# A change to a kernel

A Trainium2 kernel in raw Bass. Each change is traced through the code before it is run; then its result is given, and at the end why.

## The inputs

From the reference program:

~~~python
kernel_name = 'mk_cond_seq_d4_seqx_r4_17e415'
~~~

The reference program's inputs, by name, type and shape:

~~~text
x: float32 [32, 256, 256]
cond_1024: float32 [32, 256]
mask_BxSxSx11_ik0: int32 [32, 256, 256, 11]
L0_cond_W_mod: float32 [256, 1536]
L0_cond_b_mod: float32 [1536]
L0_cond_W_qkv: float32 [256, 3072]
L0_cond_W_out: float32 [1024, 256]
L0_cond_b_out: float32 [256]
L0_cond_W1: float32 [256, 1024]
L0_cond_b1: float32 [1024]
L0_cond_W2: float32 [1024, 256]
L0_cond_b2: float32 [256]
L1_cond_W_self: float32 [256, 512]
L1_cond_b_self: float32 [256]
L1_cond_w_bias: float32 [11]
L1_cond_b_bias: float32 []
L1_cond_Wq: float32 [2, 256, 256]
L1_cond_bq: float32 [2, 256]
L1_cond_Wk: float32 [2, 256, 256]
L1_cond_bk: float32 [2, 256]
L1_cond_Wout: float32 [2, 16, 16, 256]
L1_cond_bout: float32 [2, 256]
L2_cond_norm_g: float32 [256]
L2_cond_norm_b: float32 [256]
L2_cond_Wq: float32 [256, 256]
L2_cond_bq: float32 [256]
L2_cond_Wk: float32 [256, 256]
L2_cond_bk: float32 [256]
L2_cond_Wv: float32 [256, 256]
L2_cond_bv: float32 [256]
L2_cond_emb_W: float32 [256, 512]
L2_cond_emb_b: float32 [512]
L2_cond_sn_g: float32 [256]
L2_cond_sn_b: float32 [256]
L2_cond_out_W: float32 [256, 256]
L2_cond_out_b: float32 [256]
L3_cond_norm1_w: float32 [256]
L3_cond_film1_w: float32 [256, 512]
L3_cond_film1_b: float32 [512]
L3_cond_q_w: float32 [256, 256]
L3_cond_q_b: float32 [256]
L3_cond_k_w: float32 [256, 256]
L3_cond_k_b: float32 [256]
L3_cond_v_w: float32 [256, 256]
L3_cond_v_b: float32 [256]
L3_cond_proj_w: float32 [256, 256]
L3_cond_proj_b: float32 [256]
L3_cond_norm2_w: float32 [256]
L3_cond_film2_w: float32 [256, 512]
L3_cond_film2_b: float32 [512]
L3_cond_mlp_w1: float32 [256, 1024]
L3_cond_mlp_b1: float32 [1024]
L3_cond_mlp_w2: float32 [1024, 256]
L3_cond_mlp_b2: float32 [256]
~~~

## The kernel

This version passes the check below. Parts that the changes do not touch are left out, as marked.

~~~python
from contextlib import ExitStack
import concourse.bass as bass
from concourse import mybir
F32 = mybir.dt.float32
F32R = mybir.dt.float32r
I32 = mybir.dt.int32
ALU = mybir.AluOpType
ACT = mybir.ActivationFunctionType
AX = mybir.AxisListType
P = 128
BATCH, TOK, DIM = 32, 256, 256
TT = TOK // P
DC = DIM // P
HEADS, DH = 16, 64
INNER = HEADS * DH
GROUPS, GH = 4, 4
PAIRS = HEADS // 2
# ... lines 18 to 61 left out
           ("w_lv", 2, DIM), ("w_lo", 2, DIM), ("w_q3", 2, DIM), ("w_k3", 2, DIM), ("w_v3", 2, DIM), ("w_p3", 2, DIM),
           ("w1_3", 2, MLP), ("w2_3", FC, DIM))
SMALL_LOADS = 6
SETUP_DVE = 7
# ... lines 66 to 79 stand in the diff
            return ctx.enter_context(nc.sbuf_tensor(name, shape, dt))
        def sem(name):
            return ctx.enter_context(nc.semaphore(name))
        w = {n: sb("w_" + n, [P, k, c]) for n, k, c in WEIGHTS}
# ... lines 84 to 97 left out
        at, m = 0, {}
# ... lines 99 to 114 left out
        qk = sb("qk", [P, 3, 3, TOK], F32R)
# ... lines 116 to 120 left out
        probs_t = sb("probs_t", [P, 2, 2, TT, TOK], F32R)
        o_t = sb("o_t", [P, INNER // P, TOK])
# ... lines 123 to 135 left out
        x_back = sb("x_back", [P, TT, DIM])
# ... lines 137 to 156 left out
        def tile_b(k):
            return tmp_back[:, k, :].rearrange("p (a b) -> p a b", a=2)
# ... lines 159 to 163 left out
        ps_o = ctx.enter_context(nc.psum_tensor("ps_o", [P, 512], F32))
# ... lines 165 to 188 left out
        probs_turned, probs_high, probs_copied = sem("probs_turned"), sem("probs_high"), sem("probs_copied")
        weighted = sem("weighted")
        sum_inverted, probs_normal = sem("sum_inverted"), sem("probs_normal")
        o_low, o_copied = sem("o_low"), sem("o_copied")
        pe_mid, act_mid, dve_mid, pool_mid = (sem(n) for n in ("pe_mid", "act_mid", "dve_mid", "pool_mid"))
        pe_back, act_back, dve_back, pool_back = (sem(n) for n in ("pe_back", "act_back", "dve_back", "pool_back"))
        def step_at(steps, name, b):
            return b * len(steps) + steps.index(name) + 2
        def proj_at(kind, k, i):
# ... lines 198 to 203 stand in the diff
            with eng.Fori(2, BATCH - 1) as i:
                body(i, True, True, True, True)
            body(BATCH - 1, True, True, True, False)
# ... lines 207 to 258 left out
        def _(pe):
            mm = nc.tensor.matmul
# ... lines 261 to 305 left out
            def prelude(i):
                pe.wait_ge(za_ready, i + 1)
                if later(i):
                    pe.wait_ge(proj_copied, i * NPROJ)
                turn(ps_p[:].rearrange("p (a b) -> p a b", a=2), za).then_inc(za_turned, 1)
            def proj(kind, k, i):
# ... lines 312 to 317 left out
                if kind == "qk":
                    for c in range(2):
                        for kk in range(DC):
                            last = mm(bank_p[:, c, :], w["wqkv"][:, kk, c * INNER + k * P:c * INNER + k * P + P],
# ... lines 322 to 325 left out
            def scores(hd, i):
                pe.wait_ge(proj_copied, proj_at("qk", hd // 2, i))
                h = qk[:, hd % 3]
                for tt in range(TT):
                    cut = slice(tt * P, tt * P + P)
                    mm(ps_s[:, tt * TOK:(tt + 1) * TOK], h[0:DH, 0, cut], h[0:DH, 1, :], start=True, stop=False)
                    last = mm(ps_s[:, tt * TOK:(tt + 1) * TOK], h[:, 0, cut], h[:, 2, :], start=False, stop=True)
                last.then_inc(scored, 1)
            def turn_probs(hd, i):
                pe.wait_ge(probs_normal, i * HEADS + hd + 1)
# ... lines 336 to 358 stand in the diff
                    pe.wait_ge(dve_mid, D("z0"))
                    return turn(mid(1), tile(5))
                def up(j):
                    def run():
                        pe.wait_ge(act_mid, A("norm_h0") if j == 0 else A(f"gelu{j - 1}"))
                        return to_features(mid(0), h_mid, w["w1"], first=j * 256)
                    return run
                def down(j):
                    def run():
                        pe.wait_ge(act_mid, A(f"gelu{j}"))
                        return down_part(mid(1), g_mid[:, j % 2], w["w2"], j)
                    return run
                def x2_t():
# ... lines 372 to 379 left out
                def gat_kvw():
# ... lines 381 to 386 left out
                def gat_k():
# ... lines 388 to 395 left out
                    def run():
                        pe.wait_ge(dve_mid, D("vbd") if d == 0 else D("kbd"))
                        return to_features(mid(1 - d), tile(2), w["w_gq"], first=d * DIM)
                    return run
                def gat_s(d):
                    def run():
                        if d == 0:
                            pe.wait_ge(act_mid, A("gat_qc1"))
                        else:
                            pe.wait_ge(dve_mid, D("gat_m0"))
                        for tt in range(TT):
                            for c in range(DC):
                                last = mm(ps_m[:, tt, c * 160:(c + 1) * 160], tile(3 + d)[:, c, tt * P:tt * P + P],
                                          kbd[:, d, c, :], start=True, stop=True)
                        return last
                    return run
                def gat_e(d, tt, bank, free):
                    def run():
                        pe.wait_ge(act_mid, A(f"gat_exp{d}"))
                        free()
                        for k in range(GROUPS):
                            last = nc.tensor.transpose(ps_m[0:GAT_ROWS, bank, k * P:(k + 1) * P],
                                                       e[d][:, tt * 320 + k * GAT_ROWS:tt * 320 + (k + 1) * GAT_ROWS], ident)
                        return last
                    return run
                def gat_o(d):
                    def run():
                        pe.wait_ge(act_mid, A(f"gat_ec{d}1"))
                        for tt in range(TT):
                            for k in range(GROUPS):
                                last = mm(mid(d)[:, tt, k * 64:(k + 1) * 64], e_t[0:GAT_ROWS, tt, k * P:(k + 1) * P],
                                          vbd[0:GAT_ROWS, d, k * 64:(k + 1) * 64], start=True, stop=True)
                        return last
                    return run
                return {"attn_proj": attn_proj, "norm_t0": norm_t0, "up0": up(0), "up1": up(1), "up2": up(2), "up3": up(3),
# ... lines 431 to 433 left out
                        "gat_e00": gat_e(0, 0, 0, lambda: pe.wait_ge(dve_mid, D("gat_m1"))),
                        "gat_e01": gat_e(0, 1, 1, lambda: None),
                        "gat_e10": gat_e(1, 0, 1, lambda: pe.wait_ge(act_mid, A("gat_ec01"))),
                        "gat_e11": gat_e(1, 1, 0, lambda: pe.wait_ge(dve_mid, D("gat_n0"))),
                        "gat_o0": gat_o(0), "gat_o1": gat_o(1)}
            def back_steps(b):
# ... lines 440 to 442 left out
                    def run():
                        pe.wait_ge(dve_back, D(f"z{n}"))
                        return turn(back(0), tile_b(4))
                    return run
                def lin_q():
                    pe.wait_ge(act_back, A("norm_h1"))
                    return to_tokens(back(1), h_back, w["w_lq"])
                def lin_k():
                    return to_features(back(0), h_back, w["w_lk"])
                def lin_v():
                    pe.wait_ge(dve_back, D("lin_qb"))
                    return to_tokens(back(1), h_back, w["w_lv"])
                def lin_k_t():
# ... lines 456 to 460 left out
                def lin_q_t():
                    pe.wait_ge(dve_back, D("lin_vb"))
                    return turn(back(1), tile_b(0))
                def lin_ctx():
# ... lines 465 to 470 left out
                def lin_y():
# ... lines 472 to 478 left out
                def lin_out():
                    pe.wait_ge(dve_back, D("silu2"))
                    return to_tokens(back(1), tile_b(2), w["w_lo"])
                def q3():
                    pe.wait_ge(act_back, A("norm_h3"))
                    return to_features(back(1), h_back, w["w_q3"])
                def k3():
                    return to_features(back(0), h_back, w["w_k3"])
                def v3():
                    pe.wait_ge(act_back, A("q3_c"))
                    return to_tokens(back(1), h_back, w["w_v3"])
                def s3():
# ... lines 491 to 496 left out
                def p3_t():
                    pe.wait_ge(dve_back, D("p3_n"))
                    return turn(back(1), tile_b(3))
                def o3():
# ... lines 501 to 506 left out
                def proj3():
# ... lines 508 to 510 left out
                    def run():
                        pe.wait_ge(act_back, A("norm_h4") if j == 0 else A(f"gelu3_{j - 1}"))
                        return to_features(back(1), h_back, w["w1_3"], first=j * 256)
                    return run
                def down(j):
                    def run():
                        pe.wait_ge(act_back, A(f"gelu3_{j}"))
                        return down_part(back(0), g_back[:, j % 2], w["w2_3"], j)
                    return run
                return {"norm_t1": norm_t(1), "lin_q": lin_q, "lin_k": lin_k, "lin_v": lin_v, "lin_k_t": lin_k_t,
                        "lin_q_t": lin_q_t, "lin_ctx": lin_ctx, "lin_y": lin_y, "norm_t2": norm_t(2), "lin_out": lin_out,
                        "norm_t3": norm_t(3), "q3": q3, "k3": k3, "v3": v3, "s3": s3, "p3_t": p3_t, "o3": o3, "proj3": proj3,
                        "norm_t4": norm_t(4), "up3_0": up(0), "up3_1": up(1), "up3_2": up(2), "up3_3": up(3),
                        "down3_0": down(0), "down3_1": down(1), "down3_2": down(2), "down3": down(3)}
            def body(i, front, middle, rear, pre):
# ... lines 526 to 543 stand in the diff
                        turn_probs(hd, i)
                        if hd + 1 < HEADS:
# ... lines 546 to 564 stand in the diff
            go = nc.scalar.activation
            act.wait_ge(small_in, 16 * SMALL_LOADS)
            go(silu_cond[:, :, 0:BATCH], ha[:, :, 0:BATCH], ACT.Tanh, scale=0.5).then_inc(setup_act, 1)
            go(qs_cols[:, 0, :], cols[:, COLS["bq_a"][0]:COLS["bq_a"][0] + DC], ACT.Copy, scale=GAT_D ** -0.5)
            go(qs_cols[:, 1, :], cols[:, COLS["bq_b"][0]:COLS["bq_b"][0] + DC], ACT.Copy, scale=GAT_D ** -0.5).then_inc(act_mid, 1)
            go(qs_cols[:, 2, :], cols[:, COLS["q_b3"][0]:COLS["q_b3"][0] + DC], ACT.Copy, scale=DIM ** -0.5).then_inc(act_back, 1)
# ... lines 571 to 573 left out
            go(w["wqkv"][:, :, 0:INNER], w["wqkv"][:, :, 0:INNER], ACT.Copy, scale=DH ** -0.5).then_inc(wq_scaled, 1)
            def affine(dst, src, scale_cols, shift_cols):
                for c in range(DC):
                    last = go(dst[:, c, :], src[:, c, :], ACT.Identity, bias=shift_cols[:, c:c + 1], scale=scale_cols[:, c:c + 1])
                return last
            def prelude(i):
                act.wait_ge(za_turned, i + 1)
                act.wait_ge(cols_a_ready, i + 1)
                affine(ha, ps_p[:].rearrange("p (a b) -> p a b", a=2), cols_a[:, 0], cols_a[:, 1]).then_inc(ha_ready, 1)
            def copy_proj(kind, k, i):
                act.wait_ge(projected, proj_at(kind, k, i))
                bank_p = ps_p[:].rearrange("p (a b) -> p a b", a=2)
                if kind == "qk":
                    for hd in (2 * k, 2 * k + 1):
                        r = hd % 2 * DH
                        go(qk[0:DH, hd % 3, 0:2, :], bank_p[r:r + DH], ACT.Copy)
                        last = go(qk[DH:, hd % 3, 2, :], bank_p[r:r + DH, 1, :], ACT.Copy)
                else:
                    for kt in range(TT):
                        last = go(v[:, k % 2, kt, :, 0, :], bank_p[:, kt].rearrange("p (h d) -> p h d", d=DH), ACT.Copy)
                last.then_inc(proj_high, 1)
            def exps(hd, i):
                act.wait_ge(max_ready, i * HEADS + hd + 1)
                for tt in range(TT):
                    last = go(probs[:, hd % 2, tt, :], ps_s[:, tt * TOK:(tt + 1) * TOK], ACT.Exp,
                              bias=neg_max[:, hd % 2, tt:tt + 1], accum_out=row_sum[:, hd % 2, tt:tt + 1])
                last.then_inc(probs_ready, 1)
# ... lines 601 to 611 stand in the diff
                def norm_h0():
                    act.wait_ge(pe_mid, PE("norm_t0"))
                    act.wait_ge(dve_mid, D("cols0"))
                    affine(h_mid, mid(1), cols_mid[:, 0], cols_mid[:, 1]).then_inc(act_mid, 1)
                def gelu(j):
                    def run():
                        act.wait_ge(pe_mid, PE(f"up{j}"))
                        for c in range(2):
                            last = go(g_mid[:, j % 2, c, :], mid(0)[:, c, :], ACT.Gelu, bias=col("b1", 2 * j + c))
                        last.then_inc(act_mid, 1)
                    return run
                def x2_c():
                    act.wait_ge(pe_mid, PE("x2_t"))
                    go(tile(0), mid(0), ACT.Copy).then_inc(act_mid, 1)
# ... lines 626 to 631 left out
                    def run():
                        act.wait_ge(pe_mid, PE(f"gat_q{d}"))
                        for c in range(DC):
                            last = go(tile(3 + d)[:, c, :], mid(1 - d)[:, c, :], ACT.Identity, bias=qs_cols[:, d, c:c + 1],
                                      scale=GAT_D ** -0.5)
                        last.then_inc(act_mid, 1)
                    return run
                def gat_exp(d):
                    def run():
                        act.wait_ge(dve_mid, D(f"gat_sub{d}"))
                        go(e[d], e[d], ACT.Exp).then_inc(act_mid, 1)
                    return run
                def gat_ec(d, tt, bank):
                    def run():
                        act.wait_ge(pe_mid, PE(f"gat_e{d}{tt}"))
                        go(e_t[0:GAT_ROWS, tt, :], ps_m[0:GAT_ROWS, bank, :], ACT.Copy).then_inc(act_mid, 1)
# ... lines 648 to 651 left out
            def back_steps(b):
# ... lines 653 to 655 left out
                    def run():
                        act.wait_ge(pe_back, PE(f"norm_t{n}"))
                        if n == 1:
                            act.wait_ge(dve_back, D("cols2"))
                            s, o = COLS["norm_g"][0], COLS["norm_b"][0]
                            affine(h_back, back(0), cols[:, s:s + DC], cols[:, o:o + DC]).then_inc(act_back, 1)
                        else:
                            affine(h_back, back(0), cols_back[:, n - 2, 0], cols_back[:, n - 2, 1]).then_inc(act_back, 1)
                    return run
                def norm_h2():
                    norm_h(2)()
                    act.wait_ge(act_back, step_at(ACT_BACK, "norm_h2", b))
                    go(tile_b(1), h_back[:], ACT.Tanh, scale=0.5).then_inc(act_back, 1)
                def lin_qexp():
                    act.wait_ge(dve_back, D("lin_qsub"))
                    go(tile_b(0), tile_b(0), ACT.Exp).then_inc(act_back, 1)
# ... lines 672 to 677 left out
                def copy(dst, k, step):
                    def run():
                        act.wait_ge(pe_back, PE(step))
                        go(dst, back(k), ACT.Copy).then_inc(act_back, 1)
                    return run
                def q3_c():
                    act.wait_ge(pe_back, PE("q3"))
# ... lines 685 to 687 left out
                def k3_c():
                    act.wait_ge(pe_back, PE("k3"))
# ... lines 690 to 692 left out
                def o3_c():
                    act.wait_ge(pe_back, PE("o3"))
# ... lines 695 to 697 left out
                def exp3():
                    act.wait_ge(dve_back, D("max3"))
                    for tt in range(TT):
                        last = go(tile_b(3)[:, tt, :], back(0)[:, tt, :], ACT.Exp, bias=small_back[:, 3, tt:tt + 1],
                                  accum_out=small_back[:, 4, tt:tt + 1])
                    last.then_inc(act_back, 1)
                def gelu(j):
                    def run():
                        act.wait_ge(pe_back, PE(f"up3_{j}"))
                        for c in range(2):
                            last = go(g_back[:, j % 2, c, :], back(1)[:, c, :], ACT.Gelu, bias=col("b1_3", 2 * j + c))
                        last.then_inc(act_back, 1)
                    return run
                return {"norm_t1": norm_h(1), "lin_q": lin_qexp, "lin_k": lin_kexp, "lin_k_t": copy(tile_b(3), 0, "lin_k_t"),
                        "lin_q_t": copy(tile_b(4), 1, "lin_q_t"), "norm_t2": norm_h2, "norm_t3": norm_h(3), "q3": q3_c, "k3": k3_c,
                        "s3": exp3, "p3_t": copy(tile_b(4), 1, "p3_t"), "o3": o3_c, "norm_t4": norm_h(4),
                        "up3_0": gelu(0), "up3_1": gelu(1), "up3_2": gelu(2), "up3_3": gelu(3)}
# ... lines 715 to 750 stand in the diff
            V = nc.vector
            tt_ = V.tensor_tensor
            dve.wait_ge(setup_act, 1)
# ... lines 754 to 759 left out
            tt_(setup_rows[:, 0:DIM], ps_o[0:BATCH, 0:DIM], srow["mod_g"][0:BATCH], ALU.add)
            tt_(setup_rows[:, DIM:2 * DIM], ps_o[0:BATCH, DIM:2 * DIM], srow["mod_m"][0:BATCH], ALU.add)
# ... lines 762 to 789 left out
            tt_(gat_row[:], srow["bout_a"], srow["bout_b"], ALU.add).then_inc(setup_dve, 1)
            dve.wait_ge(setup_dve, 6)
            tt_(gat_row[:], gat_row[:], srow["b_self"], ALU.add).then_inc(setup_dve, 1)
# ... lines 793 to 825 left out
            def maxes(hd, i):
                dve.wait_ge(scored, i * HEADS + hd + 1)
                V.tensor_reduce(neg_max[:, hd % 2, :], ps_s[:].rearrange("p (a b) -> p a b", a=2), AX.X, ALU.max,
                                negate=True).then_inc(max_ready, 1)
            def normalise(hd, i):
                dve.wait_ge(probs_ready, i * HEADS + hd + 1)
                V.reciprocal(row_rec[:, hd % 2, :], row_sum[:, hd % 2, :]).then_inc(sum_inverted, 1)
                dve.wait_ge(sum_inverted, i * HEADS + hd + 1)
                for tt in range(TT):
                    last = V.tensor_scalar(probs[:, hd % 2, tt, :], probs[:, hd % 2, tt, :], row_rec[:, hd % 2, tt:tt + 1], None, ALU.mult)
                last.then_inc(probs_normal, 1)
            def low_probs(hd, i):
                dve.wait_ge(probs_high, i * HEADS + hd + 1)
                tt_(probs_t[:, hd % 2, 1], ps_t[:].rearrange("p (a b) -> p a b", a=2), probs_t[:, hd % 2, 0].bitcast(F32),
                    ALU.subtract).then_inc(probs_copied, 1)
            def low_proj(kind, k, i):
                dve.wait_ge(proj_high, proj_at(kind, k, i))
                bank_p = ps_p[:].rearrange("p (a b) -> p a b", a=2)
                if kind == "qk":
                    for hd in (2 * k, 2 * k + 1):
                        r, h = hd % 2 * DH, qk[:, hd % 3]
                        tt_(h[DH:, 0, :], bank_p[r:r + DH, 0, :], h[0:DH, 0, :].bitcast(F32), ALU.subtract)
                        last = tt_(h[0:DH, 2, :], bank_p[r:r + DH, 1, :], h[0:DH, 1, :].bitcast(F32), ALU.subtract)
                else:
                    for kt in range(TT):
# ... lines 851 to 860 stand in the diff
                def D(n): return step_at(DVE_MID, n, b)
                def PO(n): return step_at(POOL_MID, n, b)
                def attn_proj():
# ... lines 864 to 867 left out
                    dve.wait_ge(pe_mid, PE("attn_proj"))
                    tt_(x_mid[:], mid(0), per_tile(g_msa[:]), ALU.mult).then_inc(dve_mid, 1)
                    dve.wait_ge(dve_mid, D("x1_gated"))
                    dve.wait_ge(resid_ready, b + 1)
                    tt_(x_mid[:], x_mid[:], x_resid[:], ALU.add).then_inc(dve_mid, 1)
# ... lines 873 to 876 left out
                def norm_t0():
                    dve.wait_ge(pool_mid, PO("rstd0"))
                    norm_z(tile(5), x_mid, mv_mid, rstd_mid).then_inc(dve_mid, 1)
                def up0():
                    dve.wait_ge(adj_in, 16 * b + 16)
                    dve.wait_ge(dve_mid, D("z0"))
                    tt_(adj_mul, adj[:], w_bias[:].unsqueeze(1).broadcast_to([P, 2 * TT * NONGT, LABELS]), ALU.mult).then_inc(dve_mid, 1)
# ... lines 884 to 886 left out
                def up1():
# ... lines 888 to 893 left out
                def down():
                    dve.wait_ge(rows_in, 16 * b + 16)
                    dve.wait_ge(pool_mid, PO("xr2"))
                    dve.wait_ge(pe_mid, PE("down"))
                    tt_(x_mid[:], mid(1), per_tile(mod_rows[:, 0, :]), ALU.mult).then_inc(dve_mid, 1)
                    dve.wait_ge(dve_mid, D("x2_gated"))
                    tt_(x_mid[:], x_mid[:], resid_mid, ALU.add).then_inc(dve_mid, 1)
# ... lines 901 to 916 left out
                def gat_kvw():
                    dve.wait_ge(pe_mid, PE("gat_kvw"))
                    tt_(vbd[0:GAT_ROWS], mid(1, GAT_ROWS), m["head_v"][0:GAT_ROWS].unsqueeze(1).broadcast_to([GAT_ROWS, 2, DIM]),
                        ALU.mult).then_inc(dve_mid, 1)
                def gat_k():
                    dve.wait_ge(pe_mid, PE("gat_k"))
# ... lines 923 to 930 left out
                def gat_s(d):
# ... lines 932 to 936 left out
                    def run():
                        if d == 0:
                            dve.wait_ge(pool_mid, PO("acc"))
                        dve.wait_ge(pe_mid, PE(f"gat_s{d}"))
# ... lines 941 to 943 left out
                        tt_(ed, ed, bias.unsqueeze(2).broadcast_to(wide), ALU.add).then_inc(dve_mid, 1)
# ... lines 945 to 947 left out
                        tt_(ed3, ed3, small_mid[:, 1 + d, :].unsqueeze(2).broadcast_to([P, 2 * GAT_H, NONGT]), ALU.subtract).then_inc(dve_mid, 1)
                    return run
                def gat_e(d):
                    def run():
                        dve.wait_ge(act_mid, A(f"gat_exp{d}"))
                        V.tensor_reduce(small_mid[:, 1 + d, :], e[d].rearrange("p (r n) -> p r n", n=NONGT), AX.X, ALU.add).then_inc(dve_mid, 1)
                        dve.wait_ge(dve_mid, D(f"gat_den{d}"))
                        V.reciprocal(small_mid[:, 1 + d, :], small_mid[:, 1 + d, :]).then_inc(dve_mid, 1)
                    return run
                def gat_o(d):
                    def run():
                        dve.wait_ge(pe_mid, PE(f"gat_o{d}"))
                        dve.wait_ge(dve_mid, D("gat_rec1" if d == 0 else "gat_acc0"))
                        tt_(tile(0).rearrange("p t (h g) -> p (t h) g", g=GAT_D), ps_m[:, d, :].rearrange("p (r g) -> p r g", g=GAT_D),
                            small_mid[:, 1 + d, :].unsqueeze(2).broadcast_to([P, 2 * GAT_H, GAT_D]), ALU.mult).then_inc(dve_mid, 1)
                        dve.wait_ge(dve_mid, D(f"gat_n{d}"))
                        tt_(tile(5), tile(5), tile(0), ALU.add).then_inc(dve_mid, 1)
                        if d == 1:
                            dve.wait_ge(dve_mid, D("gat_acc1"))
                            if later(b):
                                dve.wait_ge(dve_back, step_at(DVE_BACK, "z1", b - 1))
# ... lines 969 to 977 stand in the diff
                def D(n): return step_at(DVE_BACK, n, b)
                def PO(n): return step_at(POOL_BACK, n, b)
                def stats(n, x):
# ... lines 981 to 983 left out
                def zed(n, x):
                    def run():
                        dve.wait_ge(pool_back, PO(f"rstd{n}"))
                        norm_z(tile_b(4), x, mv_back, rstd_back, centre=n < 3).then_inc(dve_back, 1)
                    return run
                def norm_t1():
# ... lines 990 to 995 left out
                def lin_q():
                    dve.wait_ge(pe_back, PE("lin_q"))
                    tt_(tile_b(0), back(1), per_tile(row("bq")), ALU.add).then_inc(dve_back, 1)
                    q3 = tile_b(0).rearrange("p t (h d) -> p (t h) d", d=16)
                    dve.wait_ge(dve_back, D("lin_qb"))
                    V.tensor_reduce(small_back[:, 0, :], q3, AX.X, ALU.max).then_inc(dve_back, 1)
                    dve.wait_ge(dve_back, D("lin_qmax"))
                    tt_(q3, q3, small_back[:, 0, :].unsqueeze(2).broadcast_to([P, 32, 16]), ALU.subtract).then_inc(dve_back, 1)
                def lin_k():
                    dve.wait_ge(pe_back, PE("lin_k"))
# ... lines 1006 to 1008 left out
                    tt_(small_back[:, 1, 4:6], small_back[:, 1, 2:4], cols[:, k0:k0 + DC], ALU.add).then_inc(dve_back, 1)
                    dve.wait_ge(dve_back, D("lin_kmb"))
                    tt_(small_back[:, 1, 0:2], cols[:, k0:k0 + DC], small_back[:, 1, 4:6], ALU.subtract).then_inc(dve_back, 1)
                def lin_v():
                    dve.wait_ge(pe_back, PE("lin_v"))
                    dve.wait_ge(stored, 16 * b + 16)
                    tt_(tile_b(1), back(1), per_tile(row("bv")), ALU.add).then_inc(dve_back, 1)
                def lin_k_t():
                    dve.wait_ge(act_back, A("lin_qexp"))
                    V.tensor_reduce(small_back[:, 0, :], tile_b(0).rearrange("p t (h d) -> p (t h) d", d=16), AX.X, ALU.add).then_inc(dve_back, 1)
# ... lines 1019 to 1022 left out
                def lin_ctx():
                    dve.wait_ge(pe_back, PE("lin_ctx"))
# ... lines 1025 to 1028 left out
                    last.then_inc(dve_back, 1)
                def lin_y():
                    dve.wait_ge(pe_back, PE("lin_y"))
                    tt_(tile_b(0).rearrange("p t (h d) -> p (t h) d", d=16), ps_b[:, 1, :].rearrange("p (r d) -> p r d", d=16),
# ... lines 1033 to 1040 stand in the diff
                    dve.wait_ge(cond_in, 16 * b + 16)
                    dve.wait_ge(pe_back, PE("lin_out"))
                    for tt in range(TT):
                        last = V.scalar_tensor_tensor(x_back[:, tt, :], back(1)[:, tt, :], 0.5, cond_row[:], ALU.mult, ALU.mult)
# ... lines 1045 to 1047 left out
                    tt_(x_back[:], x_back[:], resid_back[:], ALU.add).then_inc(dve_back, 1)
                    dve.wait_ge(dve_back, D("x4"))
                    stats(3, x_back)
                def v3():
                    dve.wait_ge(pe_back, PE("v3"))
                    V.tensor_copy(tile_b(2), back(1)).then_inc(dve_back, 1)
                def s3():
                    dve.wait_ge(pe_back, PE("s3"))
                    V.tensor_reduce(small_back[:, 3, 0:TT], back(0), AX.X, ALU.max, negate=True).then_inc(dve_back, 1)
                def p3_t():
# ... lines 1058 to 1060 left out
                    for tt in range(TT):
                        last = V.tensor_scalar(tile_b(3)[:, tt, :], tile_b(3)[:, tt, :], small_back[:, 4, 2 + tt:3 + tt], None, ALU.mult)
                    last.then_inc(dve_back, 1)
                def proj3():
                    dve.wait_ge(pool_back, PO("xr5"))
                    dve.wait_ge(pe_back, PE("proj3"))
                    tt_(x_back[:], back(1), resid_back[:], ALU.add).then_inc(dve_back, 1)
                    dve.wait_ge(dve_back, D("x5"))
                    stats(4, x_back)
                def down3():
# ... lines 1071 to 1118 stand in the diff
            G = nc.gpsimd
            pool.wait_ge(setup_dve, SETUP_DVE)
            G.memset(ms_back[:, 0], 0.0).then_inc(pool_mid, 1)
            G.memset(ms_back[:, 1], 0.0).then_inc(pool_back, 1)
            def prelude(i):
                pool.wait_ge(mv_a_ready, i + 1)
                G.tensor_tensor(var_a[:], mv_a[:, :, 1], eps[:, 0, :], ALU.add).then_inc(var_a_ready, 1)
                pool.wait_ge(var_a_ready, i + 1)
                G.tensor_tensor(rstd_a[:], var_a[:], minus_half[:], ALU.pow).then_inc(rstd_a_ready, 1)
            def front_resid(i):
                pool.wait_ge(gate_in, 16 * i + 16)
                pool.wait_ge(x_in, 16 * i + 16)
                if later(i):
# ... lines 1132 to 1135 left out
            def mid_steps(b):
                def D(n): return step_at(DVE_MID, n, b)
                def PO(n): return step_at(POOL_MID, n, b)
                def attn_proj():
# ... lines 1140 to 1151 left out
            def back_steps(b):
# ... lines 1153 to 1166 left out
                def norm_t1():
# ... lines 1168 to 1172 left out
                def lin_y():
                    rstd(2)
                def lin_out():
                    rstd(3)
                    G.tensor_tensor(resid_back[:], x_back[:], per_tile(row("proj_b3")), ALU.add).then_inc(pool_back, 1)
# ... lines 1178 to 1202 stand in the diff
    import numpy as np
    import concourse.bacc as bacc
    from concourse.bass_utils import run_bass_kernel_spmd
# ... lines 1206 to 1266 left out
~~~

## The check

Each version is built for the chip and then run in the instruction-level simulator with its race detector on. The run must end, and the outputs must be finite and agree with the reference within bounds. A version can fail by a data race, a semaphore race, a deadlock, NaN or inf, wrong values, a read of memory that it has not written, or a refusal by the build. The simulator fills memory that was never written with NaN and refuses most reads of bytes that still belong to an earlier tile.

## Change 1, to the kernel above

~~~diff
--- before.py
+++ after.py
@@ -66,14 +66,15 @@
 ROWS = ("b_out", "b2", "bq", "bv", "out_b", "proj_b3", "b2_3")
 SETUP_ROWS = ("b_self", "bout_a", "bout_b", "mod_g", "mod_m")
 MASKS = {"ident": P, "head_k": 8 * NONGT, "head_v": DIM, "head_c": P}
-MID_AT = {0: ("attn_proj",), 1: ("norm_t0",), 2: ("up0",), 3: ("up1", "down0"), 4: ("up2", "down1"), 5: ("up3", "down2"),
-          6: ("down",), 7: ("x2_t",), 8: ("self_feat",), 9: ("self_t",), 10: ("gat_kvw", "gat_k"),
-          11: ("gat_q0", "gat_q1"), 12: ("gat_s0",), 13: ("gat_s1",), 14: ("gat_e00", "gat_e01"), 15: ("gat_o0", "gat_e10"),
-          16: ("gat_e11",), 17: ("gat_o1",)}
-BACK_AT = {0: ("norm_t1",), 1: ("lin_q", "lin_k"), 2: ("lin_v", "lin_k_t"), 3: ("lin_q_t", "lin_ctx"), 4: ("lin_y",),
-           5: ("norm_t2",), 6: ("lin_out",), 7: ("norm_t3",), 8: ("q3", "k3"), 9: ("v3", "s3"), 10: ("p3_t",), 11: ("o3",),
-           12: ("proj3",), 13: ("norm_t4",), 14: ("up3_0",), 15: ("up3_1", "down3_0"), 16: ("up3_2", "down3_1"),
-           17: ("up3_3", "down3_2", "down3")}
+LAST_PLACE = 18
+MID_AT = {1: ("attn_proj",), 2: ("norm_t0",), 3: ("up0",), 4: ("up1", "down0"), 5: ("up2", "down1"), 6: ("up3", "down2"),
+          7: ("down",), 8: ("x2_t",), 9: ("self_feat",), 10: ("self_t",), 11: ("gat_kvw", "gat_k"),
+          12: ("gat_q0", "gat_q1"), 13: ("gat_s0",), 14: ("gat_s1",), 15: ("gat_e00", "gat_e01"), 16: ("gat_o0", "gat_e10"),
+          17: ("gat_e11",), 18: ("gat_o1",)}
+BACK_AT = {1: ("norm_t1",), 2: ("lin_q", "lin_k"), 3: ("lin_v", "lin_k_t"), 4: ("lin_q_t", "lin_ctx"), 5: ("lin_y",),
+           6: ("norm_t2",), 7: ("lin_out",), 8: ("norm_t3",), 9: ("q3", "k3"), 10: ("v3", "s3"), 11: ("p3_t",), 12: ("o3",),
+           13: ("proj3",), 14: ("norm_t4",), 15: ("up3_0",), 16: ("up3_1", "down3_0"), 17: ("up3_2", "down3_1"),
+           18: ("up3_3", "down3_2", "down3")}
 def build(nc, t, out):
     with ExitStack() as ctx:
         def sb(name, shape, dt=F32):
@@ -198,6 +199,10 @@
             return i * NPROJ + PROJ_USES.index((kind, k)) + 1
         def later(i):
             return not isinstance(i, int) or i > 0
+        def run_steps(at, steps, place):
+            for name in at.get(place, ()):
+                if name in steps:
+                    steps[name]()
         def run_schedule(eng, body):
             body(0, True, False, False, True)
             body(1, True, True, False, True)
@@ -336,23 +341,24 @@
                 if hd or later(i):
                     pe.wait_ge(probs_copied, i * HEADS + hd)
                 turn(ps_t[:].rearrange("p (a b) -> p a b", a=2), probs[:, hd % 2]).then_inc(probs_turned, 1)
-            def weigh(hd, i):
-                grp = hd // GH
-                pe.wait_ge(probs_copied, i * HEADS + hd + 1)
-                if hd % GH == 0:
+            def weigh(pair, i):
+                grp = pair // 2
+                if pair % 2 == 0:
                     pe.wait_ge(proj_copied, proj_at("v", grp, i))
-                if hd > 1 or later(i):
-                    pe.wait_ge(o_copied, i * HEADS + hd - 1)
-                for part in range(2):
-                    for kt in range(TT):
-                        last = mm(ps_o[:, hd % 2 * TOK:(hd % 2 + 1) * TOK], v[:, grp % 2, kt, hd % GH].rearrange("p a b -> p (a b)"),
-                                  probs_t[:, hd % 2, part, kt, :], start=(part + kt == 0), stop=(part + kt == 2))
+                if pair or later(i):
+                    pe.wait_ge(o_copied, i * PAIRS + pair)
+                for hd in (2 * pair, 2 * pair + 1):
+                    pe.wait_ge(probs_copied, i * HEADS + hd + 1)
+                    for part in range(2):
+                        for kt in range(TT):
+                            last = mm(ps_o[:, hd % 2 * TOK:(hd % 2 + 1) * TOK], v[:, grp % 2, kt, hd % GH].rearrange("p a b -> p (a b)"),
+                                      probs_t[:, hd % 2, part, kt, :], start=(part + kt == 0), stop=(part + kt == 2))
                 last.then_inc(weighted, 1)
             def mid_steps(b):
                 def A(n): return step_at(ACT_MID, n, b)
                 def D(n): return step_at(DVE_MID, n, b)
                 def attn_proj():
-                    pe.wait_ge(o_copied, HEADS * (b + 1))
+                    pe.wait_ge(o_copied, PAIRS * (b + 1))
                     pe.wait_ge(act_mid, b * len(ACT_MID) + 1)
                     return to_tokens(mid(0), o_t, w["w_out"])
                 def norm_t0():
@@ -526,18 +532,14 @@
                 mids = mid_steps(i - 1) if middle else {}
                 backs = back_steps(i - 2) if rear else {}
                 def run_mid(place):
-                    for name in MID_AT[place] if middle else ():
+                    for name in MID_AT.get(place, ()) if middle else ():
                         mids[name]().then_inc(pe_mid, 1)
                 def run_back(place):
-                    for name in BACK_AT[place] if rear else ():
+                    for name in BACK_AT.get(place, ()) if rear else ():
                         backs[name]().then_inc(pe_back, 1)
-                if front:
-                    proj("qk", 0, i)
-                    proj("v", 0, i)
                 run_back(0)
                 run_mid(0)
                 if front:
-                    scores(0, i)
                     proj("qk", 1, i)
                 for hd in range(HEADS):
                     if front:
@@ -546,19 +548,29 @@
                             scores(hd + 1, i)
                     run_mid(hd + 1)
                     if front:
-                        weigh(hd, i)
+                        if hd % 2 == 1:
+                            weigh(hd // 2, i)
                         if hd % 2 == 1 and (hd + 3) // 2 < PAIRS:
                             proj("qk", (hd + 3) // 2, i)
                         if hd % 4 == 2 and hd // 4 + 1 < GROUPS:
                             proj("v", hd // 4 + 1, i)
+                        if hd == 13 and pre:
+                            prelude(i + 1)
                         if hd == 14 and pre:
-                            prelude(i + 1)
+                            proj("qk", 0, i + 1)
                     run_back(hd + 1)
-                run_mid(17)
-                run_back(17)
+                if pre:
+                    scores(0, i + 1)
+                    proj("v", 0, i + 1)
+                for place in range(HEADS + 1, LAST_PLACE + 1):
+                    run_mid(place)
+                    run_back(place)
                 if isinstance(i, int) and i == 0:
                     pe.wait_ge(rest_w_in, 16 * (len(WEIGHTS) - 1))
             prelude(0)
+            proj("qk", 0, 0)
+            scores(0, 0)
+            proj("v", 0, 0)
             run_schedule(pe, body)
         @block.scalar
         def _(act):
@@ -601,11 +613,13 @@
             def high_probs(hd, i):
                 act.wait_ge(probs_turned, i * HEADS + hd + 1)
                 go(probs_t[:, hd % 2, 0], ps_t[:].rearrange("p (a b) -> p a b", a=2), ACT.Copy).then_inc(probs_high, 1)
-            def copy_o(hd, i):
-                act.wait_ge(weighted, i * HEADS + hd + 1)
-                if hd == 0 and later(i):
+            def copy_o(pair, i):
+                act.wait_ge(weighted, i * PAIRS + pair + 1)
+                if pair == 0 and later(i):
                     act.wait_ge(pe_mid, step_at(PE_MID, "attn_proj", i - 1))
-                go(o_t[hd % 2 * DH:(hd % 2 + 1) * DH, hd // 2, :], ps_o[DH:, hd % 2 * TOK:(hd % 2 + 1) * TOK], ACT.Copy).then_inc(o_low, 1)
+                for k in range(2):
+                    last = go(o_t[k * DH:(k + 1) * DH, pair, :], ps_o[DH:, k * TOK:(k + 1) * TOK], ACT.Copy)
+                last.then_inc(o_low, 1)
             def mid_steps(b):
                 def PE(n): return step_at(PE_MID, n, b)
                 def D(n): return step_at(DVE_MID, n, b)
@@ -715,36 +729,37 @@
             def body(i, front, middle, rear, pre):
                 mids = mid_steps(i - 1) if middle else {}
                 backs = back_steps(i - 2) if rear else {}
-                def run(at, steps, place):
-                    for name in at[place]:
-                        if name in steps:
-                            steps[name]()
-                if front:
-                    copy_proj("qk", 0, i)
-                    copy_proj("v", 0, i)
-                run(BACK_AT, backs, 0)
-                run(MID_AT, mids, 0)
-                if front:
-                    exps(0, i)
-                    copy_proj("qk", 1, i)
                 for hd in range(HEADS):
                     if front:
                         high_probs(hd, i)
+                        if hd and hd % 2 == 0:
+                            copy_o(hd // 2 - 1, i)
                         if hd + 1 < HEADS:
                             exps(hd + 1, i)
-                    run(MID_AT, mids, hd + 1)
-                    if front:
-                        copy_o(hd, i)
-                        if hd % 2 == 1 and (hd + 3) // 2 < PAIRS:
-                            copy_proj("qk", (hd + 3) // 2, i)
-                        if hd % 4 == 2 and hd // 4 + 1 < GROUPS:
+                        if hd % 2 == 0 and hd // 2 + 1 < PAIRS:
+                            copy_proj("qk", hd // 2 + 1, i)
+                        if hd % 4 == 3 and hd // 4 + 1 < GROUPS:
                             copy_proj("v", hd // 4 + 1, i)
                         if hd == 14 and pre:
                             prelude(i + 1)
-                    run(BACK_AT, backs, hd + 1)
-                run(MID_AT, mids, 17)
-                run(BACK_AT, backs, 17)
+                    run_steps(BACK_AT, backs, hd)
+                    if hd == 15 and pre:
+                        copy_proj("qk", 0, i + 1)
+                    run_steps(MID_AT, mids, hd + 1)
+                if pre:
+                    exps(0, i + 1)
+                if front:
+                    copy_o(PAIRS - 1, i)
+                if pre:
+                    copy_proj("v", 0, i + 1)
+                for place in range(HEADS + 1, LAST_PLACE + 1):
+                    run_steps(BACK_AT, backs, place - 1)
+                    run_steps(MID_AT, mids, place)
+                run_steps(BACK_AT, backs, LAST_PLACE)
             prelude(0)
+            copy_proj("qk", 0, 0)
+            exps(0, 0)
+            copy_proj("v", 0, 0)
             run_schedule(act, body)
         @block.vector
         def _(dve):
@@ -851,10 +866,12 @@
                         vk = v[:, k % 2, kt]
                         last = tt_(vk[:, :, 1, :], bank_p[:, kt].rearrange("p (h d) -> p h d", d=DH), vk[:, :, 0, :].bitcast(F32), ALU.subtract)
                 last.then_inc(proj_copied, 1)
-            def add_o(hd, i):
-                dve.wait_ge(o_low, i * HEADS + hd + 1)
-                o = o_t[hd % 2 * DH:(hd % 2 + 1) * DH, hd // 2, :]
-                tt_(o, ps_o[0:DH, hd % 2 * TOK:(hd % 2 + 1) * TOK], o, ALU.add).then_inc(o_copied, 1)
+            def add_o(pair, i):
+                dve.wait_ge(o_low, i * PAIRS + pair + 1)
+                for k in range(2):
+                    o = o_t[k * DH:(k + 1) * DH, pair, :]
+                    last = tt_(o, ps_o[0:DH, k * TOK:(k + 1) * TOK], o, ALU.add)
+                last.then_inc(o_copied, 1)
             def mid_steps(b):
                 def PE(n): return step_at(PE_MID, n, b)
                 def A(n): return step_at(ACT_MID, n, b)
@@ -969,9 +986,11 @@
                                 dve.wait_ge(pool_back, step_at(POOL_BACK, "xr4", b - 1))
                             V.scalar_tensor_tensor(x3[:], tile(5), 0.0, x_mid[:], ALU.max, ALU.add).then_inc(dve_mid, 1)
                     return run
-                return {"attn_proj": attn_proj, "norm_t0": norm_t0, "up0": up0, "up1": up1, "down": down, "self_feat": self_feat,
-                        "self_t": self_t, "gat_kvw": gat_kvw, "gat_k": gat_k, "gat_s0": gat_s(0), "gat_s1": gat_s(1),
-                        "gat_e00": gat_e(0), "gat_e01": gat_e(1), "gat_o0": gat_o(0), "gat_o1": gat_o(1)}
+                before = {"norm_t0": norm_t0}
+                after = {"attn_proj": attn_proj, "up0": up0, "up1": up1, "down": down, "self_feat": self_feat,
+                         "self_t": self_t, "gat_kvw": gat_kvw, "gat_k": gat_k, "gat_s0": gat_s(0), "gat_s1": gat_s(1),
+                         "gat_e00": gat_e(0), "gat_e01": gat_e(1), "gat_o0": gat_o(0), "gat_o1": gat_o(1)}
+                return before, after
             def back_steps(b):
                 def PE(n): return step_at(PE_BACK, n, b)
                 def A(n): return step_at(ACT_BACK, n, b)
@@ -1033,8 +1052,7 @@
                         small_back[:, 0, :].unsqueeze(2).broadcast_to([P, 32, 16]), ALU.mult).then_inc(dve_back, 1)
                     dve.wait_ge(dve_back, D("y"))
                     stats(2, tile_b(0))
-                def norm_t2():
-                    zed(2, tile_b(0))()
+                def silu2():
                     dve.wait_ge(act_back, A("lin_tanh"))
                     V.scalar_tensor_tensor(tile_b(2), tile_b(1), 1.0, h_back[:], ALU.add, ALU.mult).then_inc(dve_back, 1)
                 def lin_out():
@@ -1071,48 +1089,57 @@
                     dve.wait_ge(pool_back, PO("xr6"))
                     dve.wait_ge(pe_back, PE("down3"))
                     tt_(y_out, back(0), resid_back[:], ALU.add).then_inc(dve_back, 1)
-                return {"norm_t1": norm_t1, "lin_q": lin_q, "lin_k": lin_k, "lin_v": lin_v, "lin_k_t": lin_k_t, "lin_ctx": lin_ctx,
-                        "lin_y": lin_y, "norm_t2": norm_t2, "lin_out": lin_out, "norm_t3": zed(3, x_back), "v3": v3, "s3": s3,
-                        "p3_t": p3_t, "proj3": proj3, "norm_t4": zed(4, x_back), "down3": down3}
+                before = {"norm_t1": norm_t1, "norm_t2": zed(2, tile_b(0)), "norm_t3": zed(3, x_back), "p3_t": p3_t,
+                          "norm_t4": zed(4, x_back)}
+                after = {"lin_q": lin_q, "lin_k": lin_k, "lin_v": lin_v, "lin_k_t": lin_k_t, "lin_ctx": lin_ctx,
+                         "lin_y": lin_y, "norm_t2": silu2, "lin_out": lin_out, "v3": v3, "s3": s3, "proj3": proj3, "down3": down3}
+                return before, after
             def body(i, front, middle, rear, pre):
-                mids = mid_steps(i - 1) if middle else {}
-                backs = back_steps(i - 2) if rear else {}
-                def run(at, steps, place):
-                    for name in at[place]:
-                        if name in steps:
-                            steps[name]()
-                if front:
-                    low_proj("qk", 0, i)
-                    low_proj("v", 0, i)
-                run(BACK_AT, backs, 0)
-                run(MID_AT, mids, 0)
-                if front:
-                    maxes(0, i)
-                    low_proj("qk", 1, i)
-                    normalise(0, i)
+                mids_before, mids = mid_steps(i - 1) if middle else ({}, {})
+                backs_before, backs = back_steps(i - 2) if rear else ({}, {})
+                run_steps(BACK_AT, backs_before, 0)
                 for hd in range(HEADS):
                     if front:
-                        low_probs(hd, i)
                         if hd + 1 < HEADS:
                             maxes(hd + 1, i)
-                    run(MID_AT, mids, hd + 1)
-                    if hd == 11 and pre:
+                        low_probs(hd, i)
+                        if hd and hd % 2 == 0:
+                            add_o(hd // 2 - 1, i)
+                        if hd + 1 < HEADS:
+                            normalise(hd + 1, i)
+                        if hd % 2 == 0 and hd // 2 + 1 < PAIRS:
+                            low_proj("qk", hd // 2 + 1, i)
+                        if hd % 4 == 3 and hd // 4 + 1 < GROUPS:
+                            low_proj("v", hd // 4 + 1, i)
+                    if hd == 12 and pre:
                         prelude_stats(i + 1)
+                    run_steps(BACK_AT, backs, hd)
+                    run_steps(BACK_AT, backs_before, hd + 1)
                     if hd == 13 and pre:
                         prelude_z(i + 1)
-                    if front:
-                        if hd + 1 < HEADS:
-                            normalise(hd + 1, i)
-                        add_o(hd, i)
-                        if hd % 2 == 1 and (hd + 3) // 2 < PAIRS:
-                            low_proj("qk", (hd + 3) // 2, i)
-                        if hd % 4 == 2 and hd // 4 + 1 < GROUPS:
-                            low_proj("v", hd // 4 + 1, i)
-                    run(BACK_AT, backs, hd + 1)
-                run(MID_AT, mids, 17)
-                run(BACK_AT, backs, 17)
+                    if hd == 15 and pre:
+                        low_proj("qk", 0, i + 1)
+                    run_steps(MID_AT, mids, hd + 1)
+                    run_steps(MID_AT, mids_before, hd + 2)
+                if pre:
+                    maxes(0, i + 1)
+                if front:
+                    add_o(PAIRS - 1, i)
+                if pre:
+                    normalise(0, i + 1)
+                    low_proj("v", 0, i + 1)
+                for place in range(HEADS + 1, LAST_PLACE + 1):
+                    run_steps(BACK_AT, backs, place - 1)
+                    run_steps(BACK_AT, backs_before, place)
+                    run_steps(MID_AT, mids, place)
+                    run_steps(MID_AT, mids_before, place + 1)
+                run_steps(BACK_AT, backs, LAST_PLACE)
             prelude_stats(0)
             prelude_z(0)
+            low_proj("qk", 0, 0)
+            maxes(0, 0)
+            normalise(0, 0)
+            low_proj("v", 0, 0)
             run_schedule(dve, body)
         @block.gpsimd
         def _(pool):
@@ -1178,25 +1205,23 @@
                 def proj3():
                     rstd(4)
                     G.tensor_tensor(resid_back[:], x_back[:], per_tile(row("b2_3")), ALU.add).then_inc(pool_back, 1)
-                return {"norm_t1": norm_t1, "lin_y": lin_y, "lin_out": lin_out, "proj3": proj3}
+                return {"norm_t1": norm_t1}, {"lin_y": lin_y, "lin_out": lin_out, "proj3": proj3}
             def body(i, front, middle, rear, pre):
                 mids = mid_steps(i - 1) if middle else {}
-                backs = back_steps(i - 2) if rear else {}
-                def run(at, steps, place):
-                    for name in at[place]:
-                        if name in steps:
-                            steps[name]()
-                run(BACK_AT, backs, 0)
-                run(MID_AT, mids, 0)
+                backs_before, backs = back_steps(i - 2) if rear else ({}, {})
                 for hd in range(HEADS):
-                    run(MID_AT, mids, hd + 1)
-                    if hd == 1 and front:
+                    run_steps(BACK_AT, backs, hd)
+                    if hd == 12 and pre:
+                        prelude(i + 1)
+                    run_steps(BACK_AT, backs_before, hd + 1)
+                    if hd == 3 and front:
                         front_resid(i)
-                    if hd == 11 and pre:
-                        prelude(i + 1)
-                    run(BACK_AT, backs, hd + 1)
-                run(MID_AT, mids, 17)
-                run(BACK_AT, backs, 17)
+                    run_steps(MID_AT, mids, hd + 1)
+                for place in range(HEADS + 1, LAST_PLACE + 1):
+                    run_steps(BACK_AT, backs, place - 1)
+                    run_steps(BACK_AT, backs_before, place)
+                    run_steps(MID_AT, mids, place)
+                run_steps(BACK_AT, backs, LAST_PLACE)
             prelude(0)
             run_schedule(pool, body)
 def kernel(**inputs):
~~~

### Trace

1. The hunks, in order.
   - Constants: `MID_AT` and `BACK_AT` shift up by one place (1 to 18); `LAST_PLACE = 18` is new.
   - A shared `run_steps` uses `at.get(place, ())`.
   - PE `weigh` goes per pair: `ps_o`, `v`, `probs_t`; semaphores `weighted` and `o_copied`, counted in `PAIRS`. `attn_proj` waits for `PAIRS * (b + 1)`.
   - PE body: `qk 0`, `scores(0)` and `v 0` of image i+1 move into body i (`ps_p`, `ps_s`); `prelude(i + 1)` moves to head 13.
   - ACT: `copy_o` per pair (`o_t`, `o_low`); the body is reordered.
   - DVE: `add_o` per pair; steps are split into before and after dicts; `norm_t2` splits into `zed(2)` and `silu2`; the body is reordered.
   - Pool: back steps are split; `front_resid` moves to head 3 and `prelude` to head 12.

2. Pair counters. `copy_o` waits `weighted` for `i * PAIRS + pair + 1`, `add_o` waits `o_low` for the same number, and `weigh` waits `o_copied` for `i * PAIRS + pair`. Image 0 pair 0: no wait, then 1, 1, 1. Image 0 pair 1: `weigh` waits 1. Image 5 pair 0: 40, which is all of images 0 to 4. Image 31 pair 7: `weigh` waits 255 and `add_o` raises to 256. `attn_proj` for b=31 waits 8*32 = 256. The units agree everywhere they are printed.

3. Does `weigh` clear its own sums? Both heads fill halves (columns 0 to 255 and 256 to 511) of the single 2 KiB bank of `ps_o`. The Trainium skill's PSUM page says a starting matmul clears written bits over the bank, not data. Head 2p has issued its four matmuls before head 2p+1 starts, so the cleared bits concern a finished group. The next pair writes only after `o_copied`, so PE never writes beside the ACT or DVE read, and DVE reads only after `o_low`. No bank conflict arises here.

4. Is `probs_t` overwritten before the later `weigh`? `high_probs(2p+2)` writes slot 0 after `probs_turned` of head 2p+2. PE issues that transpose at hd=2p+2, after `weigh(p)` at hd=2p+1. The Trainium skill's TensorE page says matmuls complete in program order, and the transpose is one. For head 3, slot 1 was read by `weigh(0)` at hd=1. The slots are safe.

5. Projection order must be one sequence on three engines, since `proj_at` takes an index. PE: qk0, v0, qk1, hd1 qk2, hd2 v1, hd3 qk3, hd5 qk4, hd6 v2, hd7 qk5, hd9 qk6, hd10 v3, hd11 qk7. ACT and DVE: qk0, v0, hd0 qk1, hd2 qk2, hd3 v1, hd4 qk3, hd6 qk4, hd7 v2, hd8 qk5, hd10 qk6, hd11 v3, hd12 qk7. These match, and PE's old order was the same, so the unseen `PROJ_USES` still fits. The inner waits of `proj` are left out and unchanged.

6. `qk` has three slots. Does qk0 of image i+1 hit a live head? It writes slots 0 and 1; slot 0 belongs to head 15. PE issues `scores(15)` at hd=14 before `proj("qk", 0, i + 1)`, so `projected` comes after that read. qk1 writes slots 2 and 0; slot 0 holds head 0, and `scores(0)` now precedes v0 and qk1 on PE. In a middle trip, qk4 (heads 8, 9; slots 2, 0) overwrites heads 5 and 6; PE projects it at hd=5 after `scores(6)`. This holds.

7. `ps_s`, `probs`, `row_sum`: `scores(0, i+1)` has no explicit wait for `exps(15, i)`. PE has passed `turn_probs(15)`, which waits `probs_normal` for i*16+16; that increment follows `probs_ready`, hence the exps. `exps(0, i+1)` writes `probs` slot 0, read by `turn_probs(14)`, earlier on PE than the scores it needs. Ordered.

8. `v`: v0 of i+1 writes slot 0, last read by pairs 4 and 5 (hd 9 and 11). v1 writes slot 1, last read by pair 7 of the image before; PE projects it at hd=2 of the next body. v2 (hd=6) follows pairs 0 and 1 (hd 1, 3). All reads are earlier on PE than the projection.

9. `prelude(i+1)` on PE at hd=13 overwrites `ps_p` and waits `proj_copied` for (i+1)*NPROJ, supplied by DVE `low_proj("qk", 7)` at hd=12. `za_ready` comes from `prelude_z` at DVE hd=13. Ahead of it stand `maxes(14)`, fed by `scores(14)` issued earlier in PE hd=13; `proj3`, fed by PE place 13 at hd=12; and `norm_t4`, fed by Pool place 13. No cycle. ACT `prelude` at hd=14 needs `copy_o(6)`, whose `weigh(6)` precedes the PE prelude, and `exps(15)`, whose scores precede qk0.

10. Image boundary, as a deadlock question. PE: place 16 of mid, `weigh(7)`, place 16 of back, `scores(0)`, `v 0`, places 17 and 18. ACT: copy qk0, place 16 of mid, `exps(0)`, `copy_o(7)`, copy v0, gelu3_1. DVE: low qk0, `maxes(0)`, `add_o(7)`, `normalise(0)`, low v0. `scores(0)` needs only low qk0, which precedes `maxes(0)`; `copy_o(7)` needs `weigh(7)`, already issued. PE place 17 waits for gelu3_1, which ACT reaches after v0, and PE issued v0 first. Place 18: `up3_3` waits gelu3_2 (ACT BACK 17), and `down3` waits gelu3_3, fed by the earlier `up3_3`. The chain drains. The starting calls before `run_schedule` follow the same order on the three engines.

11. Step counters. DVE mid runs after(p), then before(p+1): attn_proj, norm_t0, up0, as before. DVE back: lin_y after(5), z2 before(6), silu2 after(6), lin_out after(7), z3 before(8), v3 and s3 after(10), p3_t before(11), proj3 after(13), z4 before(14). The increment sequence is the old one, so `step_at` indices hold. Last places: ACT covers BACK 0 to 15 in the loop, 16 and 17 in the tail, 18 at the end; DVE and Pool likewise. No place is missed or run twice.

12. DVE `p3_t` at hd=10 needs `exp3` by ACT BACK(10), which needs `max3`, just before it on DVE. `silu2` waits `lin_tanh`, so `h_back` and `tile_b(1)` are complete.

13. `o_t`: `copy_o(0, i)` on ACT at hd=2 waits `pe_mid` for attn_proj of i-1, issued by PE at hd=0; that waits `o_copied` for 8*i, raised in the previous body's end. No circle. `attn_proj` on `mid(0)` still waits for all of the former image's `act_mid`.

14. Pool: `front_resid(i)` at hd=3 follows x1 of i-1 on DVE (hd=0); its inner wait lines are left out. DVE reads its result only in body i+1. `prelude` at hd=12 is fed by `prelude_stats` at DVE hd=12 and consumed at hd=13. It closes.

15. Weighing: no fault was met. The riskiest new access is the copy of qk0 of image i+1 into slot 0 while head 15 still belongs to image i; the order of `scores(hd + 1, i)` ahead of `proj("qk", 0, i + 1)` on PE closes it. What remains is the unseen waits in `proj` and the load queue. The forecast is a pass.

Verdict before the run: it passes the check (chance of passing: 87 in 100).

### Result

The version passed the check.

## Why change 1 passed

A near version failed with a data race:

~~~text
PsumBankConflict: PSUM bank conflict (core 0): Activation READ(ps_o) and the earlier PE WRITE(ps_o) both use PSUM bank 2, partitions 64-95, and nothing orders them: the earlier instruction is PE instruction #102 and engine Activation is only synchronized with PE instructions through #94.
Prior Instruction I-352 :  PE Matmult out=[dt.float32@ps_o_set+256:[[512, 128], [1, 256]]] in=[dt.float32r@probs_t_set+1792:[[2048, 128], [1, 256]], dt.float32r@v_set+640:[[2048, 128], [1, 128]]] start_tensor_calc=False stop_tensor_calc=True tile_size=(128, 128) tile_position=(0, 0)  update:S[weighted]++1
[cut]
~~~

From that version to this one (the hunks that bear on the fault; 4 others are left out):

~~~diff
--- before.py
+++ after.py
@@ -342,15 +342,16 @@
                     pe.wait_ge(probs_copied, i * HEADS + hd)
                 turn(ps_t[:].rearrange("p (a b) -> p a b", a=2), probs[:, hd % 2]).then_inc(probs_turned, 1)
-            def weigh(hd, i):
-                grp = hd // GH
-                pe.wait_ge(probs_copied, i * HEADS + hd + 1)
-                if hd % GH == 0:
+            def weigh(pair, i):
+                grp = pair // 2
+                if pair % 2 == 0:
                     pe.wait_ge(proj_copied, proj_at("v", grp, i))
-                if hd > 1 or later(i):
-                    pe.wait_ge(o_copied, i * HEADS + hd - 1)
-                for part in range(2):
-                    for kt in range(TT):
-                        last = mm(ps_o[:, hd % 2 * TOK:(hd % 2 + 1) * TOK], v[:, grp % 2, kt, hd % GH].rearrange("p a b -> p (a b)"),
-                                  probs_t[:, hd % 2, part, kt, :], start=(part + kt == 0), stop=(part + kt == 2))
+                if pair or later(i):
+                    pe.wait_ge(o_copied, i * PAIRS + pair)
+                for hd in (2 * pair, 2 * pair + 1):
+                    pe.wait_ge(probs_copied, i * HEADS + hd + 1)
+                    for part in range(2):
+                        for kt in range(TT):
+                            last = mm(ps_o[:, hd % 2 * TOK:(hd % 2 + 1) * TOK], v[:, grp % 2, kt, hd % GH].rearrange("p a b -> p (a b)"),
+                                      probs_t[:, hd % 2, part, kt, :], start=(part + kt == 0), stop=(part + kt == 2))
                 last.then_inc(weighted, 1)
             def mid_steps(b):
@@ -548,6 +549,6 @@
                     run_mid(hd + 1)
                     if front:
-                        if hd:
-                            weigh(hd - 1, i)
+                        if hd % 2 == 1:
+                            weigh(hd // 2, i)
                         if hd % 2 == 1 and (hd + 3) // 2 < PAIRS:
                             proj("qk", (hd + 3) // 2, i)
@@ -615,9 +614,11 @@
                 act.wait_ge(probs_turned, i * HEADS + hd + 1)
                 go(probs_t[:, hd % 2, 0], ps_t[:].rearrange("p (a b) -> p a b", a=2), ACT.Copy).then_inc(probs_high, 1)
-            def copy_o(hd, i):
-                act.wait_ge(weighted, i * HEADS + hd + 1)
-                if hd == 0 and later(i):
+            def copy_o(pair, i):
+                act.wait_ge(weighted, i * PAIRS + pair + 1)
+                if pair == 0 and later(i):
                     act.wait_ge(pe_mid, step_at(PE_MID, "attn_proj", i - 1))
-                go(o_t[hd % 2 * DH:(hd % 2 + 1) * DH, hd // 2, :], ps_o[DH:, hd % 2 * TOK:(hd % 2 + 1) * TOK], ACT.Copy).then_inc(o_low, 1)
+                for k in range(2):
+                    last = go(o_t[k * DH:(k + 1) * DH, pair, :], ps_o[DH:, k * TOK:(k + 1) * TOK], ACT.Copy)
+                last.then_inc(o_low, 1)
             def mid_steps(b):
                 def PE(n): return step_at(PE_MID, n, b)
@@ -732,6 +733,6 @@
                     if front:
                         high_probs(hd, i)
-                        if hd > 1:
-                            copy_o(hd - 2, i)
+                        if hd and hd % 2 == 0:
+                            copy_o(hd // 2 - 1, i)
                         if hd + 1 < HEADS:
                             exps(hd + 1, i)
@@ -868,8 +867,10 @@
                         last = tt_(vk[:, :, 1, :], bank_p[:, kt].rearrange("p (h d) -> p h d", d=DH), vk[:, :, 0, :].bitcast(F32), ALU.subtract)
                 last.then_inc(proj_copied, 1)
-            def add_o(hd, i):
-                dve.wait_ge(o_low, i * HEADS + hd + 1)
-                o = o_t[hd % 2 * DH:(hd % 2 + 1) * DH, hd // 2, :]
-                tt_(o, ps_o[0:DH, hd % 2 * TOK:(hd % 2 + 1) * TOK], o, ALU.add).then_inc(o_copied, 1)
+            def add_o(pair, i):
+                dve.wait_ge(o_low, i * PAIRS + pair + 1)
+                for k in range(2):
+                    o = o_t[k * DH:(k + 1) * DH, pair, :]
+                    last = tt_(o, ps_o[0:DH, k * TOK:(k + 1) * TOK], o, ALU.add)
+                last.then_inc(o_copied, 1)
             def mid_steps(b):
                 def PE(n): return step_at(PE_MID, n, b)
@@ -1103,6 +1104,6 @@
                             maxes(hd + 1, i)
                         low_probs(hd, i)
-                        if hd > 1:
-                            add_o(hd - 2, i)
+                        if hd and hd % 2 == 0:
+                            add_o(hd // 2 - 1, i)
                         if hd + 1 < HEADS:
                             normalise(hd + 1, i)
~~~

The weakest place is `ps_o`: both heads of a pair share one PSUM bank, in columns 0–255 and 256–511. These lines keep engines apart there. `last.then_inc(weighted, 1)` now follows both heads' matmuls, `copy_o` waits for that count, `add_o` waits for `o_low` before it raises `o_copied`, and the next `weigh` waits `pe.wait_ge(o_copied, i * PAIRS + pair)`.

The near version counted heads. `weigh(hd)` waited `o_copied` for `i * HEADS + hd - 1`, which covers head hd-2, the same half, but not head hd-1, which ACT may be reading in the other half; for head 1 of image 0 the test `if hd > 1 or later(i)` skipped even that wait. The message shows that: a PE write at `ps_o_set+256` and an Activation read in bank 2, partitions 64-95, unordered. Offsets `probs_t_set+1792` (slot 1, part 1, kt 1) and `v_set+640` (kt 1, second head) fit head 1; the reader is likely `copy_o(0, 0)`.

The older passing kernel had the same per-head wait. There `copy_o(0)` preceded `high_probs(1)` on ACT and `add_o(0)` preceded `low_probs(1)` on DVE, so `probs_copied` at 2 ordered `weigh(1)`. Moving `copy_o` and `add_o` to `hd - 2` removed that cover.

The rule is the message's, and the Trainium skill's PSUM page agrees: exclusion goes by bank and quadrant, not by columns.

On a chip. No chip run of this version is shown, and a pass in the simulator leaves that open.

The trace in hindsight. The forecast was right. Step 3 decided it, together with step 2's counts: the next pair waits for `o_copied`. Step 3 left unsaid that `weighted` rises only after the second head's matmuls, which is what keeps ACT off the bank while that head is written. 

Step 15 chose the `qk` slot 0 copy as the riskiest access; the near version's run points to the `ps_o` bank.

Steps 5 and 14 leaned on left-out lines: `PROJ_USES` with the inner waits of `proj`, and the waits of `front_resid`. The pass settles these doubts for the simulator.

To carry over. When PSUM copies are deferred past later matmuls, check that the writer waits for every reader of the whole bank, not just of its own columns. Look for an older order on another semaphore that had been covering a too-weak wait.
